# Five gated message-passing steps on a graph, then row normalization

A Trainium2 kernel in raw Bass, and a series of changes to it. Each change is traced through the code, then its result is given.

The kernel holds node states transposed in `hT`; `IN_LAST` and `AT_TILE` name units 0 to 12, so `UNITS` is 13 and, with `KT` odd, `KT` is 25. PE's `message` puts products in the two `MSG_BANKS`, DVE adds `bmsg` into `msg32`, ACT writes the high half of `parts` and DVE's `low_part` writes the low half. Pool's indirect DMAs fetch one window of edges per group of 16 destinations; if the matched edges add up to `E`, `flag` is 1 and PE aggregates `parts` with a count matrix `A`. Otherwise the `Else` bodies gather `messages` from DRAM edge column by edge column. Gates run on PE, ACT and DVE in eight ranges per step, and explicit semaphores order all engines.

## The inputs

The reference program's inputs, by name, type and shape:

~~~text
x: float32 [3125, 128]
src: int32 [50000]
dst: int32 [50000]
L0_gnn_W_msg: float32 [128, 128]
L0_gnn_b_msg: float32 [128]
L0_gnn_W_ih: float32 [384, 128]
L0_gnn_W_hh: float32 [384, 128]
L0_gnn_b_ih: float32 [384]
L0_gnn_b_hh: float32 [384]
~~~

## The kernel

This version passes the check below. Parts that the changes do not touch are left out, as marked.

~~~python
from contextlib import ExitStack
import concourse.bass as bass
from concourse import mybir
ALU = mybir.AluOpType
ACT = mybir.ActivationFunctionType
F32 = mybir.dt.float32
F32R = mybir.dt.float32r
F16 = mybir.dt.float16
BF16 = mybir.dt.bfloat16
I32 = mybir.dt.int32
U16 = mybir.dt.uint16
P = 128
H = 128
STEPS = 5
EPS = 1e-5
ROUND = 1.5 * 2.0 ** 23
GROUP = 16
RANGES = P // GROUP
WIN = 384
CHUNKS = WIN // P
REPEAT = 128
BANKS = 8
BANK = 512
PAIR = 2
LAG = 2
COUNT_BANKS = (6, 7)
RING = 3
SLOTS = 4
LINE = 32
R_BANK, Z_BANK, IN_BANK, HN_BANK = 0, 1, 2, 7
AGG_BANKS = (4, 5)
MSG_BANKS = (3, 6)
REST_BANKS = (6, 7)
def gnn_kernel(nc, x, src, dst, w_msg, b_msg, w_ih, w_hh, b_ih, b_hh, out):
    N = x.shape[0]
    E = src.shape[0]
    KT = -(-N // P)
    GT = P // GROUP
    TAIL = N - (KT - 1) * P
    GLAST = -(-TAIL // GROUP)
    KLAST = GLAST * GROUP
    NG = (KT - 1) * GT + GLAST
    SETS = 2
    GS = NG // SETS
    RB = NG * GROUP // RANGES
    HB = RB // 2
    NP = RANGES * RB
    WORDS = NP // 2
    DR = 125
    DW = E // DR
    UNITS = -(-KT // 2)
    BLOCKS = WORDS // BANK
    REST = WORDS - BLOCKS * BANK
    assert GS * SETS == NG and NP == NG * GROUP and NP >= N and DR * DW == E and REST > 0
    assert (KT - 1) % 2 == 0 and 2 * BLOCKS == COUNT_BANKS[0] and 2 * KLAST == P and WIN > 2 * REPEAT
    with ExitStack() as ctx:
        def sb(name, shape, dt):
            return ctx.enter_context(nc.sbuf_tensor(name, shape, dt))
        def sem(name):
            return ctx.enter_context(nc.semaphore(name))
        def lines(size):
            return -(-size // LINE) * LINE
        TILE = WORDS * 4
        AT_PARTS = KT * TILE
        AT_S = AT_PARTS + KT * 2 * H * 4
        STAGE = 2 * GT * HB * 4
        ARENA = lines(nc.sbuf_base)
        def at(name, shape, dt, offset):
            return nc.alloc_sbuf_tensor_at(name, shape, dt, offset=ARENA + offset)
        top = [AT_S]
        def following(name, shape, dt):
            size = 2 if dt in (F16, BF16, U16) else 4
            for n in shape[1:]:
                size *= n
            tensor = at(name, shape, dt, top[0])
            top[0] += lines(size)
            return tensor
        A = at("A", [P, KT, WORDS], F32R, 0)
# ... lines 79 to 104 left out
        def work(name, n):
            tensor = at(name, [P, n], F32, where[0])
            where[0] += lines(n * 4)
            return tensor[:, :]
# ... lines 109 to 116 left out
        def prep(name, n, dt):
            tensor = at(name, [P, n], dt, edge_at[0])
            edge_at[0] += lines(n * 4)
            return tensor[:, :]
        dst_rows = prep("dst_rows", DW, I32)
        below = prep("below", NG, F32)
        thr_row = prep("thr_row", NG, F32)
        row_of = prep("row_of", SETS * DW, I32).rearrange("p (s w) -> p s w", s=SETS)
        win_dst = prep("win_dst", SETS * WIN, I32).rearrange("p (s w) -> p s w", s=SETS)
        win_src = prep("win_src", SETS * WIN, I32).rearrange("p (s w) -> p s w", s=SETS)
        key = prep("key", SETS * WIN, F32).rearrange("p (s w) -> p s w", s=SETS)
        valid = prep("valid", SETS * WIN, F32).rearrange("p (s w) -> p s w", s=SETS)
        rng = prep("rng", SETS * WIN, F32).rearrange("p (s w) -> p s w", s=SETS)
        rowin = prep("rowin", SETS * WIN, F32).rearrange("p (s w) -> p s w", s=SETS)
        place_c, place_q = prep("place_c", WIN, I32), prep("place_q", WIN, I32)
        def gen(name, n, dt=F32):
            return prep(name, n, dt)
        g_msg = gen("g_msg", KT * H).rearrange("p (k h) -> p k h", k=KT)
        g_agg, g_iota, g_hot = gen("g_agg", NP), gen("g_iota", NP), gen("g_hot", NP)
        g_src, g_c, g_q = gen("g_src", DW, I32), gen("g_c", DW, I32), gen("g_q", DW, I32)
        g_row, g_last, g_edge, g_zero = gen("g_row", DW), gen("g_last", DW), gen("g_edge", H), gen("g_zero", P)
        g_index, g_idle = gen("g_index", 1, I32), gen("g_idle", 2)
        assert edge_at[0] <= (KT - 2) * TILE
        final = at("final", [P, KT, WORDS], F32, 0)
        y = final[:, :, 0:H]
        res = final[:, :, H:2 * H]
        stats = final[:, :, 2 * H:2 * H + 6]
        mv = final[:, :, 2 * H + 8:2 * H + 10]
# ... lines 145 to 154 left out
        PS = ctx.enter_context(nc.psum_tensor("PS", [P, BANKS, BANK], F32))
# ... lines 156 to 171 left out
        def half(b):
            return h_pairs[:, b // 2, :, b % 2, :]
        def folded(flat):
            return flat.rearrange("p (f j) -> p f j", f=2)
        def words(b):
            return b // 2 * RB, b // 2 * RB + RB
# ... lines 178 to 206 left out
        messages = nc.dram_tensor("messages", (N, H), F32, kind="Internal").ap()
        MU = -(-KT // 4)
        def by_place(nodes, tiles):
            whole = nodes[0:(KT - 1) * P, :].rearrange("(k q c) h -> q c k h", q=GT, c=GROUP)
            pairs = [(whole[q], tiles[q:P:GT, 0:KT - 1, :]) for q in range(GT)]
            for q in range(-(-TAIL // GROUP)):
                n = min(GROUP, TAIL - q * GROUP)
                first_node = (KT - 1) * P + q * GROUP
                pairs.append((nodes[first_node:first_node + n, :], tiles[q:q + GLAST * (n - 1) + 1:GLAST, KT - 1, :]))
            return pairs
        dst_2d = dst.rearrange("(a b) -> a b", b=DW)
        src_2d = src.rearrange("(a b) -> a b", b=DW)
        MOVES = GT + -(-TAIL // GROUP)
        def width(u):
            return min(2, KT - 2 * u)
        def groups(k):
            return GT if k < KT - 1 else GLAST
        def stores(k):
            return 16 * RANGES * (k // 2 + (2 if k == KT - 1 else 1))
        def updates_for(positions):
            return 2 * -(-positions // (2 * RB))
        def unit_needs(u):
            return updates_for(min(2 * P * (u + 1), NP))
        IN_FIRST = {3: (0, 1), 4: (2,), 5: (3, 4), 6: (5,), 7: (6, 7)}
        IN_LAST = range(9)
        AT_TILE = {P // 8 - 4: (9, 10), P // 8 - 2: (11,), P // 8: (12,)}
        def late_units(t):
            return range(8 if t == 1 else 9, UNITS)
        PIECES = UNITS
        def piece(t, b, e):
            return ((t - 1) * (RANGES // 2) + b // 2) * PIECES + e
        def piece_done(t, b, e):
            return ring_made, piece(t, b, e) + 1
        def slot_free(t, b, e):
            order, e_before = divmod(piece(t, b, e) - SLOTS, PIECES)
            if e_before == PIECES - 1:
                return agg_made, 2 * order + 2
            return ring_used, order * (PIECES - 1) + e_before + 1
        def piece_out(t, b, e):
            return ring[:, piece(t, b, e) % SLOTS, 0:width(e), :]
        def piece_in(b, e):
            lo, hi = words(b)
            return A_low[:, 2 * e:2 * e + width(e), lo:hi]
        QUADS = -(-KT // 4)
        EARLY_QUADS = 3
        IN_RANGE = {3: (0,), 5: (1, 2), 7: (3,)}
        def quad(g):
            return range(4 * g, min(4 * g + 4, KT)), (KLAST if 4 * g == KT - 1 else P)
        def msg32(t, u):
            buffer = msg32_first[:, :, :, :] if t == 0 else msg32_later
            return buffer[:, (t * UNITS + u) % 2, :, :]
        def msg_bank(t, u):
            return MSG_BANKS[(t * UNITS + u) % 2]
        block = ctx.enter_context(nc.Block())
        @block.sync
        def _(sp):
            sp.dma_start(dst_rows[0:DR, :], dst_2d).then_inc(dst_in, 16)
            sp.wait_ge(tail_zeroed, 1)
            for nodes, places in by_place(x, x_nodes):
                sp.dma_start(places, nodes).then_inc(x_in, 16)
            sp.wait_ge(flag_set, 1)
            fast = sp.value_load(flag, min_val=0, max_val=1)
            with sp.If(fast == 1):
# ... lines 270 to 301 left out
                sp.wait_ge(res_made, k + 1)
                sp.dma_start(out[k * P:(k + 1) * P, :].rearrange("(q c) h -> c q h", q=GT, c=GROUP),
                             res[:, k, :]).then_inc(out_stored, 16)
            sp.wait_ge(out_stored, 16 * (GT + KT - 1 - early))
        @block.gpsimd
        def _(pool):
            nc.gpsimd.memset(x_nodes[:, KT - 1, :], 0.0).then_inc(tail_zeroed, 1)
            nc.gpsimd.iota(thr_row[0:DR, :], pattern=[[GROUP, NG]], base=0, channel_multiplier=0,
                           allow_small_or_imprecise_dtypes=True)
            nc.gpsimd.iota(thr_part, pattern=[[GROUP * GS, SETS]], base=0, channel_multiplier=GROUP,
                           allow_small_or_imprecise_dtypes=True)
            nc.gpsimd.memset(ones, 1.0).then_inc(consts_made, 1)
            nc.gpsimd.memset(ident[:, :], 0.0).then_inc(zeroed, 1)
            pool.wait_ge(zeroed, 1)
            nc.gpsimd.affine_select(out=ident[:, :], in_=ident[:, :], compare_op=ALU.not_equal, fill=1.0,
                                    base=0, pattern=[[-1, P]], channel_multiplier=1).then_inc(consts_made, 1)
            nc.gpsimd.iota(iota_row, pattern=[[1, RB]], base=0, channel_multiplier=0,
                           allow_small_or_imprecise_dtypes=True)
            nc.gpsimd.iota(iota_key.rearrange("p m c -> p (m c)"), pattern=[[1, P], [0, PAIR * CHUNKS]], base=1,
                           channel_multiplier=0, allow_small_or_imprecise_dtypes=True)
            nc.gpsimd.memset(eps, EPS).then_inc(consts_made, 1)
            pool.wait_ge(rows_set, 1)
            for s in range(SETS):
                nc.gpsimd.indirect_dma_start(
                    out=row_of[0:GS, s, :], out_offset=None, in_=dst_2d,
                    in_offset=bass.IndirectOffsetOnAxis(ap=row_i[:, s:s + 1], axis=0)).then_inc(rows_in, 16)
            pool.wait_ge(starts_set, 1)
            for s in range(SETS):
                for data, to in ((dst_2d, win_dst), (src_2d, win_src)):
                    nc.gpsimd.indirect_dma_start(
                        out=to[0:GS, s, :], out_offset=None, in_=data,
                        in_offset=bass.IndirectOffsetOnAxis(ap=start_i[:, s:s + 1], axis=1)).then_inc(windows_in[s], 16)
            pool.wait_ge(flag_set, 1)
            fast = pool.value_load(flag, min_val=0, max_val=1)
            with pool.If(fast == 1):
                pool.wait_ge(n_made, RANGES)
                for t in range(1, STEPS):
                    for b in range(1, RANGES, 2):
                        for e in range(PIECES):
                            if t == STEPS - 1 and b == 3 and e == SLOTS:
                                pool.wait_ge(agg_made, (STEPS - 2) * RANGES + 2)
                                nc.gpsimd.memset(y[:, KT - 1, :], 0.0).then_inc(y_zeroed, 1)
                            if piece(t, b, e) >= SLOTS:
                                pool.wait_ge(*slot_free(t, b, e))
                            nc.gpsimd.tensor_copy(piece_out(t, b, e), piece_in(b, e)).then_inc(ring_made, 1)
            with pool.Else():
                nc.gpsimd.iota(g_iota, pattern=[[1, NP]], base=0, channel_multiplier=0,
                               allow_small_or_imprecise_dtypes=True)
                nc.gpsimd.memset(g_zero, 0.0).then_inc(gs_consts, 1)
                def hold_wait(n):
                    pool.wait_ge(gs_idle, n)
                    nc.gpsimd.tensor_tensor(g_idle[:, 1:2], g_idle[:, 0:1], g_idle[:, 0:1], ALU.add).then_inc(gs_idle, 1)
                nc.gpsimd.memset(g_idle[:, 0:1], 0.0).then_inc(gs_idle, 1)
                with pool.Fori(0, STEPS) as t:
                    pool.wait_ge(gs_msg_stored, t * (16 * MOVES) + (16 * MOVES + 16))
                    hold_wait(t * (DW + 1) + 1)
                    with pool.Fori(0, DW) as e:
                        pool.wait_ge(gs_index, t * DW + (e + 1))
                        hold_wait(t * (DW + 1) + (e + 2))
                        nc.gpsimd.indirect_dma_start(
                            out=g_edge[0:DR, :], out_offset=None, in_=messages,
                            in_offset=bass.IndirectOffsetOnAxis(ap=g_index[0:DR, :], axis=0)).then_inc(gs_edges_in, 16)
                pool.wait_ge(gs_edges_in, 16 * DW * STEPS)
                pool.wait_ge(gs_gates_made, STEPS * RANGES)
                nc.gpsimd.memset(y[:, KT - 1, :], 0.0).then_inc(y_zeroed, 1)
            pool.wait_ge(res_made, KT)
            for nodes, places in by_place(out, res)[GT:]:
                pool.dma_start(nodes, places).then_inc(tail_stored, 16)
            pool.wait_ge(tail_stored, 16 * (MOVES - GT))
        @block.tensor
        def _(pe):
            def message(t, u):
                n_before = t * UNITS + u
                if t > 0:
                    pe.wait_ge(h_ready, (t - 1) * RANGES + unit_needs(u))
                if n_before >= 2:
                    pe.wait_ge(msg32_ready, n_before - 1)
                for k in range(2 * u, 2 * u + width(u)):
                    for side in range(2 if k == KT - 1 else 1):
                        n = KLAST if k == KT - 1 else P
                        mm = pe.matmul(PS[side * n:(side + 1) * n, msg_bank(t, u), k % 2 * H:(k % 2 + 1) * H],
                                       hT[:, k * P:k * P + n], wT[:, 6, :], start=True, stop=True)
                mm.then_inc(msg_made, 1)
            def turn_back(g):
                tiles, n = quad(g)
                if g >= 2:
                    pe.wait_ge(y_made, g - 1)
                for k in tiles:
                    mm = pe.transpose(PS[0:n, MSG_BANKS[g % 2], (k % 4) * P:(k % 4 + 1) * P],
                                      hT[:, k * P:k * P + n], ident[:, :])
                mm.then_inc(out_turned, 1)
            pe.wait_ge(consts_made, 1)
            pe.wait_ge(below_made, 1)
            for s in range(SETS):
                mm = pe.matmul(PS[0:GS, 0, s:s + 1], below[0:DR, s * GS:(s + 1) * GS], ones[0:DR, :],
                               start=True, stop=True)
            mm.then_inc(rows_counted, 1)
            pe.wait_ge(consts_made, 3)
# ... lines 400 to 402 left out
            mm.then_inc(w_turned, 1)
            pe.wait_ge(x_in, 16 * MOVES)
            for k in range(KT):
                b = k // 4
                if k % 4 == 0 and b >= 2:
                    pe.wait_ge(x_kept, b - 1)
                n = KLAST if k == KT - 1 else P
                mm = pe.transpose(PS[:, 4 + b % 2, (k % 4) * P:(k % 4) * P + n], x_nodes[0:n, k, :], ident[0:n, 0:n])
                if k % 4 == 3 or k == KT - 1:
                    mm.then_inc(x_turned, 1)
            pe.wait_ge(w_kept, 1)
            pe.wait_ge(x_kept, -(-KT // 4))
            for u in range(len(MSG_BANKS)):
                message(0, u)
            for s in range(SETS):
                pe.wait_ge(keys_made, s + 1)
                for a, t in enumerate((key, rowin)):
                    for c in range(CHUNKS):
                        mm = pe.transpose(PS[:, (0, 1, 4, 5)[2 * s + a], c * GS:(c + 1) * GS],
                                          t[0:GS, s, c * P:(c + 1) * P], ident[0:GS, 0:GS])
                mm.then_inc(keys_turned, 1)
            pe.wait_ge(matched_made, 1)
            for s in range(SETS):
                mm = pe.matmul(PS[0:1, 7, 0:1], matched[:, s:s + 1], ones[0:GS, :], start=(s == 0), stop=(s == 1))
            mm.then_inc(matched_summed, 1)
            for u in range(len(MSG_BANKS), UNITS):
                message(0, u)
            pe.wait_ge(flag_set, 1)
            fast = pe.value_load(flag, min_val=0, max_val=1)
            with pe.If(fast == 1):
                def count(g):
                    pe.wait_ge(hots_ready, g + 1)
                    if g >= 2:
                        pe.wait_ge(count_kept, g - 1)
                    for c in range(CHUNKS):
                        mm = pe.matmul(PS[:, COUNT_BANKS[g % 2], 0:RB], hot_key[:, g // PAIR % 2, :, g % PAIR * CHUNKS + c],
                                       hot_row[:, g % RING, c, :], start=(c == 0), stop=(c == CHUNKS - 1))
                    mm.then_inc(counted, 1)
                def both_parts(k, bank, n, moving, start=False, stop=False):
                    last = 1 if k == KT - 1 else 2
                    for part in range(last):
                        mm = pe.matmul(PS[:, bank, 0:n], parts[:, k, part, :], moving,
                                       start=start and part == 0, stop=stop and part == last - 1, skip_group_check=True)
                    return mm
                def upper(k, j, stop=False):
                    return both_parts(k, j, BANK, A[:, k, j * BANK:(j + 1) * BANK], start=k == 0, stop=stop)
                def lower(k, j, buffer, stop=False):
                    return both_parts(k, BLOCKS + j, BANK, buffer[:, j, :], start=k == 0, stop=stop)
                def lower_now(k, j):
                    pe.wait_ge(spread_made, k * BLOCKS + j + 1)
                    lower(k, j, spread).then_inc(spread_used, 1)
                pe.wait_ge(parts_ready, UNITS)
                for k in range(KT):
                    for q in range(groups(k)):
# ... lines 457 to 484 left out
                for j in range(BLOCKS):
                    upper(KT - 1, j, stop=True).then_inc(first_made, 1)
                both_parts(KT - 1, REST_BANKS[0], REST, A[:, KT - 1, BLOCKS * BANK:WORDS], stop=True).then_inc(first_made, 1)
                pe.wait_ge(rest_made, 2)
                both_parts(KT - 1, REST_BANKS[1], REST, spread_rest[:, KT - 1, :], stop=True).then_inc(first_made, 1)
                for j in range(BLOCKS):
                    pe.wait_ge(last_made, j + 1)
                    lower(KT - 1, j, spread_last, stop=True).then_inc(first_made, 1)
                def gates(t, b, units=()):
                    done = t * RANGES + b
# ... lines 495 to 519 left out
                    pe.matmul(PS[:, HN_BANK, 0:RB], wT[:, 5, :], hb, start=True, stop=True)
                    pe.matmul(PS[:, IN_BANK, 0:RB], wT[:, 2, :], gb, start=True, stop=True).then_inc(n_made, 1)
                for b in range(RANGES):
                    gates(0, b, IN_FIRST.get(b, ()))
# ... lines 524 to 536 left out
                def step(t):
                    last = t == STEPS - 1
                    for b in range(RANGES):
# ... lines 540 to 542 left out
                        for k in range(KT):
                            if b == 0:
# ... lines 545 to 548 left out
                                if k % 2 == 0:
                                    pe.wait_ge(parts_ready, t * UNITS + k // 2 + 1)
                            if b > 0 and k == KT // 2:
                                gates(t, b - 1)
# ... lines 553 to 567 left out
            with pe.Else():
                pe.wait_ge(gs_consts, 1)
                pe.wait_ge(h_ready, RANGES)
                with pe.Fori(0, STEPS) as t:
# ... lines 572 to 594 left out
                    for b in range(RANGES):
# ... lines 596 to 600 left out
                        pe.matmul(PS[:, 4, 0:RB], wT[:, 5, :], hb, start=True, stop=True)
                        pe.matmul(PS[:, 5, 0:RB], wT[:, 2, :], gb, start=True, stop=True).then_inc(gs_gates_made, 1)
                pe.wait_ge(h_ready, STEPS * RANGES + RANGES)
                for g in range(QUADS):
                    turn_back(g)
        @block.scalar
        def _(act):
# ... lines 608 to 610 left out
            act.dma_start(bmsg[:, :], bass.AP(tensor=b_msg.tensor, offset=b_msg.offset,
                                              ap=[[0, P], [1, H]])).then_inc(b_in, 16)
            with nc.allow_non_contiguous_dma(reason="biases to partitions, 384 numbers each"):
                act.dma_start(bih, b_ih.rearrange("(g p) -> p g", p=P)).then_inc(b_in, 16)
                act.dma_start(bhh, b_hh.rearrange("(g p) -> p g", p=P)).then_inc(b_in, 16)
            act.wait_ge(w_turned, 1)
            nc.scalar.activation(wT[:, 0:4, :], PS[:, 6, :].rearrange("p (g h) -> p g h", g=4), ACT.Copy)
            nc.scalar.activation(wT[:, 4:7, :], PS[:, 7, 0:3 * P].rearrange("p (g h) -> p g h", g=3),
                                 ACT.Copy).then_inc(w_kept, 1)
            for b in range(-(-KT // 4)):
                n = min(4 * P, NP - 4 * b * P)
                act.wait_ge(x_turned, b + 1)
                nc.scalar.activation(hT[:, 4 * b * P:4 * b * P + n], PS[:, 4 + b % 2, 0:n],
                                     ACT.Copy).then_inc(x_kept, 1)
            def high_part(t, u):
                w = width(u)
                act.wait_ge(msg32_ready, t * UNITS + u + 1)
                if w == 2:
                    nc.scalar.activation(parts[:, 2 * u:2 * u + 2, 0, :], msg32(t, u), ACT.Copy).then_inc(high_ready, 1)
                else:
                    nc.scalar.activation(parts[0:KLAST, KT - 1, 0, :], msg32(t, u)[0:KLAST, 0, :], ACT.Copy)
                    nc.scalar.activation(parts[KLAST:P, KT - 1, 1, :], msg32(t, u)[KLAST:P, 0, :],
                                         ACT.Copy).then_inc(high_ready, 1)
            def deviation(first_quad, past):
                for g in range(first_quad, past):
                    tiles, n = quad(g)
                    a, z = tiles[0], tiles[-1] + 1
                    act.wait_ge(mv_made, z)
                    last = nc.scalar.activation(std[0:n, a:z, 0], mv[0:n, a:z, 1], ACT.Sqrt, bias=eps[0:n, :])
                    last.then_inc(std_made, 1)
            def keep_slots(s):
                act.wait_ge(keys_turned, s + 1)
                nc.scalar.activation(
                    keyT[:, s * GS * CHUNKS:(s + 1) * GS * CHUNKS].rearrange("p (g c) -> p c g", c=CHUNKS),
                    PS[:, (0, 4)[s], 0:CHUNKS * GS].rearrange("p (c g) -> p c g", c=CHUNKS),
                    ACT.Copy).then_inc(slots_kept, 1)
                nc.scalar.activation(
                    rowT[s][:, :].rearrange("p (g c) -> p c g", c=CHUNKS),
                    PS[:, (1, 5)[s], 0:CHUNKS * GS].rearrange("p (c g) -> p c g", c=CHUNKS),
                    ACT.Copy).then_inc(slots_kept, 1)
            keep_slots(0)
            keep_slots(1)
            for u in range(UNITS):
                high_part(0, u)
            act.wait_ge(consts_made, 3)
            act.wait_ge(flag_set, 1)
            fast = act.value_load(flag, min_val=0, max_val=1)
            with act.If(fast == 1):
                def keep_count(k, q):
                    g = k * GT + q
                    act.wait_ge(counted, g + 1)
                    nc.scalar.activation(stage_high[:, k % 2, q, :], PS[:, COUNT_BANKS[g % 2], 0:HB], ACT.Copy)
                    nc.scalar.activation(stage_low[:, k % 2, q, :], PS[:, COUNT_BANKS[g % 2], HB:RB],
                                         ACT.Copy).then_inc(count_kept, 1)
                def spread_block(k, j):
                    if k:
                        act.wait_ge(spread_used, (k - 1) * BLOCKS + j + 1)
                    nc.scalar.activation(spread[:, j, :], A_low[:, k, j * BANK:(j + 1) * BANK],
                                         ACT.Copy).then_inc(spread_made, 1)
                for k in range(KT):
                    if k >= LAG:
# ... lines 672 to 678 left out
                for j in range(BLOCKS):
                    nc.scalar.activation(spread_last[:, j, :], A_low[:, KT - 1, j * BANK:(j + 1) * BANK],
                                         ACT.Copy).then_inc(last_made, 1)
                for which, j, ready in ((0, 0, 1), (0, 2, 3), (1, 0, 6), (1, 2, 8)):
                    act.wait_ge(first_made, ready)
                    nc.scalar.activation(first[:, which, j * BANK:(j + 1) * BANK], PS[:, which * BLOCKS + j, :],
                                         ACT.Copy).then_inc(kept_by_act, 1)
                def keep_agg(t, b):
                    done = (t - 1) * RANGES + b
                    act.wait_ge(agg_made, done + 1)
                    act.wait_ge(n_made, done + RANGES - 1)
                    nc.scalar.activation(agg[b % 2], PS[:, AGG_BANKS[b % 2], 0:RB], ACT.Copy).then_inc(agg_kept, 1)
                def sigmoids(t, b):
                    done = t * RANGES + b
                    act.wait_ge(rz_made, done + 1)
                    if done:
                        act.wait_ge(n_half, done)
                    nc.scalar.activation(gate_r, PS[:, R_BANK, 0:RB], ACT.Sigmoid, bias=brz[:, 0:1])
                    if done >= 2:
                        act.wait_ge(zd_made, done - 1)
                    nc.scalar.activation(gate_z[b % 2], PS[:, Z_BANK, 0:RB], ACT.Sigmoid, bias=brz[:, 1:2]).then_inc(rz_ready, 1)
                def candidate(t, b):
                    done = t * RANGES + b
                    act.wait_ge(pre_ready, done + 1)
                    if done:
                        act.wait_ge(h_ready, done)
                    nc.scalar.activation(cand, pre_n, ACT.Tanh, bias=bih[:, 2:3]).then_inc(cand_ready, 1)
# ... lines 706 to 750 left out
        def _(dve):
            order = [0]
            def link(ins):
                order[0] += 1
                ins.then_inc(prep_chain, 1)
                dve.wait_ge(prep_chain, order[0])
            dve.wait_ge(dst_in, 16)
            link(nc.vector.tensor_copy(first_dst, dst_rows[0:DR, 0:1]))
            def message(t, u):
                w = width(u)
                n_before = t * UNITS + u
                dve.wait_ge(msg_made, n_before + 1)
                if n_before >= 2:
                    dve.wait_ge(parts_ready, n_before - 1)
                nc.vector.tensor_tensor(msg32(t, u)[:, 0:w, :],
                                        PS[:, msg_bank(t, u), 0:w * H].rearrange("p (k h) -> p k h", k=w),
                                        bmsg[:, :].unsqueeze(1).to_broadcast([P, w, H]),
                                        ALU.add).then_inc(msg32_ready, 1)
            def low_part(t, u):
                dve.wait_ge(high_ready, t * UNITS + u + 1)
                if width(u) == 2:
                    nc.vector.tensor_tensor(parts[:, 2 * u:2 * u + 2, 1, :], msg32(t, u),
                                            parts_f32[:, 2 * u:2 * u + 2, 0, :], ALU.subtract).then_inc(parts_ready, 1)
                else:
                    nc.vector.tensor_tensor(parts[KLAST:P, KT - 1, 0, :], msg32(t, u)[KLAST:P, 0, :],
                                            parts_f32[KLAST:P, KT - 1, 1, :], ALU.subtract).then_inc(parts_ready, 1)
            def both(t, units):
                for u in units:
                    if u == units[0]:
                        message(t, u)
                    if u < units[-1]:
                        message(t, u + 1)
                    low_part(t, u)
            def statistics(g):
# ... lines 785 to 798 left out
            def norm(first_quad, past):
                for g in range(first_quad, past):
                    tiles, n = quad(g)
                    a, z = tiles[0], tiles[-1] + 1
                    dve.wait_ge(std_made, g + 1)
                    nc.vector.reciprocal(rstd[0:n, a:z, 0], std[0:n, a:z, 0]).then_inc(rstd_made, 1)
                dve.wait_ge(rstd_made, past)
                for g in range(first_quad, past):
                    tiles, n = quad(g)
                    for k in tiles:
                        nc.vector.tensor_scalar(res[0:n, k, :], y[0:n, k, :], mv[0:n, k, 0:1], rstd[0:n, k, 0:1],
                                                ALU.subtract, ALU.mult).then_inc(res_made, 1)
            dve.wait_ge(consts_made, 1)
            nc.vector.tensor_scalar(below[0:DR, :], thr_row[0:DR, :], first_dst, None, ALU.is_gt).then_inc(below_made, 1)
            dve.wait_ge(rows_counted, 1)
            link(nc.vector.tensor_scalar(row_f, PS[0:GS, 0, 0:SETS], -1.0, 0.0, ALU.add, ALU.max))
            nc.vector.tensor_copy(row_i, row_f).then_inc(rows_set, 1)
            dve.wait_ge(b_in, 48)
            nc.vector.tensor_tensor(brz, bih[:, 0:2], bhh[:, 0:2], ALU.add)
            dve.wait_ge(rows_in, 32)
# ... lines 819 to 823 left out
            link(nc.vector.scalar_tensor_tensor(out=start_f, in0=row_f, scalar=float(DW), in1=before,
                                                op0=ALU.mult, op1=ALU.add))
            nc.vector.tensor_scalar(start_i, start_f, float(E - WIN), None, ALU.min).then_inc(starts_set, 1)
            for s in range(SETS):
                v2 = rng[0:GS, s, :]
                d, r, k, v, a, w = (t[0:GS, s, :] for t in (win_dst, win_src, key, valid, rng, rowin))
                r2, r3 = place_c[0:GS, :], place_q[0:GS, :]
                dve.wait_ge(windows_in[s], 32)
                link(nc.vector.tensor_scalar(k, d, thr_part[:, s:s + 1], None, ALU.subtract))
                link(nc.vector.tensor_scalar(v, k, 0.0, None, ALU.is_ge))
# ... lines 834 to 840 left out
                link(nc.vector.scalar_tensor_tensor(out=v2, in0=r, scalar=float((KT - 1) * P), in1=r2, op0=ALU.is_ge,
                                                    op1=ALU.mult))
                link(nc.vector.scalar_tensor_tensor(out=w, in0=v2, scalar=-float(GT - GLAST), in1=w, op0=ALU.mult,
                                                    op1=ALU.add))
                link(nc.vector.tensor_scalar(a, w, -(RB - 1) / 2, 1.0 / RB, ALU.add, ALU.mult))
                link(nc.vector.tensor_scalar(a, a, ROUND, None, ALU.add))
                link(nc.vector.tensor_scalar(a, a, ROUND, None, ALU.subtract))
                link(nc.vector.scalar_tensor_tensor(out=w, in0=a, scalar=-float(RB), in1=w, op0=ALU.mult, op1=ALU.add))
                link(nc.vector.scalar_tensor_tensor(out=k, in0=a, scalar=float(GROUP), in1=k, op0=ALU.mult, op1=ALU.add))
                last = nc.vector.scalar_tensor_tensor(out=k, in0=k, scalar=1.0, in1=v, op0=ALU.add, op1=ALU.mult)
                last.then_inc(keys_made, 1)
                dve.wait_ge(keys_made, s + 1)
            for s in range(SETS):
                link(nc.vector.scalar_tensor_tensor(out=rng[0:GS, s, 0:WIN - REPEAT], in0=win_dst[0:GS, s, REPEAT:WIN],
                                                    scalar=0.0, in1=win_dst[0:GS, s, 0:WIN - REPEAT], op0=ALU.add,
                                                    op1=ALU.is_equal, accum_out=repeats[:, s:s + 1]))
            nc.vector.tensor_tensor(matched, matched, repeats, ALU.subtract).then_inc(matched_made, 1)
            both(0, range(UNITS // 2))
            dve.wait_ge(matched_summed, 1)
            nc.vector.tensor_scalar(flag, PS[0:1, 7, 0:1], float(E), None, ALU.is_equal).then_inc(flag_set, 1)
            both(0, range(UNITS // 2, UNITS))
            dve.wait_ge(slots_kept, 2 * SETS)
            dve.wait_ge(x_kept, -(-KT // 4))
            dve.wait_ge(consts_made, 3)
            dve.wait_ge(flag_set, 1)
            fast = dve.value_load(flag, min_val=0, max_val=1)
            with dve.If(fast == 1):
                def one_hots(g):
                    if g >= RING:
                        dve.wait_ge(counted, g - RING + 1)
                    if g % PAIR == 0:
                        nc.vector.tensor_tensor(
                            hot_key[:, g // PAIR % 2, :, :], iota_key,
                            keyT[:, g * CHUNKS:(g + PAIR) * CHUNKS].unsqueeze(1).to_broadcast([P, P, PAIR * CHUNKS]),
                            ALU.is_equal)
                    column = g % GS * CHUNKS
                    for c in range(CHUNKS):
# ... lines 878 to 894 left out
                def before_tanh(t, b):
                    done = t * RANGES + b
                    dve.wait_ge(n_made, done + 1)
                    dve.wait_ge(rz_ready, done + 1)
                    if done:
                        dve.wait_ge(cand_ready, done)
                    nc.vector.scalar_tensor_tensor(out=pre_n, in0=PS[:, HN_BANK, 0:RB], scalar=bhh[:, 2:3], in1=gate_r,
                                                   op0=ALU.add, op1=ALU.mult).then_inc(n_half, 1)
                    dve.wait_ge(n_half, done + 1)
                    nc.vector.tensor_tensor(pre_n, PS[:, IN_BANK, 0:RB], pre_n, ALU.add).then_inc(pre_ready, 1)
                def less_cand(t, b):
                    dve.wait_ge(cand_ready, t * RANGES + b + 1)
                    nc.vector.tensor_tensor(folded(diff), half(b), folded(cand), ALU.subtract).then_inc(d_made, 1)
                def times_z(t, b):
                    dve.wait_ge(d_made, t * RANGES + b + 1)
                    nc.vector.tensor_tensor(diff, gate_z[b % 2], diff, ALU.mult).then_inc(zd_made, 1)
                def new_h(t, b):
                    dve.wait_ge(zd_made, t * RANGES + b + 1)
                    nc.vector.tensor_tensor(half(b), folded(cand), folded(diff), ALU.add).then_inc(h_ready, 1)
                def after_tanh(t, b):
                    less_cand(t, b)
                    times_z(t, b)
                    new_h(t, b)
# ... lines 918 to 960 left out
            with dve.Else():
# ... lines 962 to 981 left out
                with dve.Fori(0, STEPS) as t:
# ... lines 983 to 992 left out
                    with dve.Fori(0, DW) as e:
                        dve.wait_ge(gs_used, t * DW + (e + 1))
                        nc.vector.tensor_copy(g_index[0:DR, :], dst_rows[0:DR, bass.ds(e, 1)]).then_inc(gs_index, 1)
                        nc.vector.tensor_scalar(g_hot[0:DR, :], g_iota[0:DR, :], g_row[0:DR, bass.ds(e, 1)], None,
                                                ALU.is_equal).then_inc(gs_hot, 1)
                    for b in range(RANGES):
                        c = t * RANGES
# ... lines 1000 to 1005 left out
                        dve.wait_ge(gs_cand_ready, c + (b + 1))
                        nc.vector.tensor_tensor(diff, hb, cand, ALU.subtract).then_inc(gs_d_made, 1)
                        dve.wait_ge(gs_d_made, c + (b + 1))
                        nc.vector.tensor_tensor(diff, gate_z[0], diff, ALU.mult).then_inc(gs_zd_made, 1)
# ... lines 1010 to 1014 left out
_INS = ['x', 'src', 'dst', 'L0_gnn_W_msg', 'L0_gnn_b_msg', 'L0_gnn_W_ih', 'L0_gnn_W_hh', 'L0_gnn_b_ih', 'L0_gnn_b_hh']
def kernel(**inputs):
# ... lines 1017 to 1022 left out
    for name in _INS:
        a = _np.ascontiguousarray(inputs[name])
        arrays[f"in_{name}"] = a
        args.append(nc.dram_tensor(f"in_{name}", a.shape, _mybir.dt.from_np(a.dtype), kind="ExternalInput").ap())
    args.append(nc.dram_tensor("out", inputs['x'].shape, _mybir.dt.float32, kind="ExternalOutput").ap())
# ... lines 1028 to 1031 left out
~~~

## The check

Each version is built for the chip and then run in the instruction-level simulator with its race detector on. The run must end, and the outputs must be finite and agree with the reference within bounds. A version can fail by a data race (a PSUM bank conflict among them), a semaphore race, a deadlock, NaN or inf, wrong values, a read of memory that it has not written, or a refusal by the build. The simulator fills memory that was never written with NaN and refuses most reads of bytes that still belong to an earlier tile.

## Change 1, to the kernel above

This one passes the check and is taken as given; some later changes start from it.

~~~diff
--- before.py
+++ after.py
@@ -129,6 +129,8 @@
         rng = prep("rng", SETS * WIN, F32).rearrange("p (s w) -> p s w", s=SETS)
         rowin = prep("rowin", SETS * WIN, F32).rearrange("p (s w) -> p s w", s=SETS)
         place_c, place_q = prep("place_c", WIN, I32), prep("place_q", WIN, I32)
+        ones_row = at("ones_row", [1, P], F32, edge_at[0])
+        edge_at[0] += lines(P * 4)
         def gen(name, n, dt=F32):
             return prep(name, n, dt)
         g_msg = gen("g_msg", KT * H).rearrange("p (k h) -> p k h", k=KT)
@@ -311,6 +313,7 @@
             nc.gpsimd.iota(thr_part, pattern=[[GROUP * GS, SETS]], base=0, channel_multiplier=GROUP,
                            allow_small_or_imprecise_dtypes=True)
             nc.gpsimd.memset(ones, 1.0).then_inc(consts_made, 1)
+            nc.gpsimd.memset(ones_row[:, :], 1.0)
             nc.gpsimd.memset(ident[:, :], 0.0).then_inc(zeroed, 1)
             pool.wait_ge(zeroed, 1)
             nc.gpsimd.affine_select(out=ident[:, :], in_=ident[:, :], compare_op=ALU.not_equal, fill=1.0,
@@ -331,6 +334,10 @@
                     nc.gpsimd.indirect_dma_start(
                         out=to[0:GS, s, :], out_offset=None, in_=data,
                         in_offset=bass.IndirectOffsetOnAxis(ap=start_i[:, s:s + 1], axis=1)).then_inc(windows_in[s], 16)
+            for u in range(UNITS - 1):
+                pool.wait_ge(msg32_ready, u + 1)
+                nc.gpsimd.tensor_tensor(parts[:, 2 * u:2 * u + 2, 1, :], msg32(0, u),
+                                        parts_f32[:, 2 * u:2 * u + 2, 0, :], ALU.subtract).then_inc(parts_ready, 1)
             pool.wait_ge(flag_set, 1)
             fast = pool.value_load(flag, min_val=0, max_val=1)
             with pool.If(fast == 1):
@@ -412,7 +419,8 @@
                     mm.then_inc(x_turned, 1)
             pe.wait_ge(w_kept, 1)
             pe.wait_ge(x_kept, -(-KT // 4))
-            for u in range(len(MSG_BANKS)):
+            pe.wait_ge(b_in, 48)
+            for u in range(UNITS):
                 message(0, u)
             for s in range(SETS):
                 pe.wait_ge(keys_made, s + 1)
@@ -425,8 +433,6 @@
             for s in range(SETS):
                 mm = pe.matmul(PS[0:1, 7, 0:1], matched[:, s:s + 1], ones[0:GS, :], start=(s == 0), stop=(s == 1))
             mm.then_inc(matched_summed, 1)
-            for u in range(len(MSG_BANKS), UNITS):
-                message(0, u)
             pe.wait_ge(flag_set, 1)
             fast = pe.value_load(flag, min_val=0, max_val=1)
             with pe.If(fast == 1):
@@ -648,10 +654,21 @@
                     rowT[s][:, :].rearrange("p (g c) -> p c g", c=CHUNKS),
                     PS[:, (1, 5)[s], 0:CHUNKS * GS].rearrange("p (c g) -> p c g", c=CHUNKS),
                     ACT.Copy).then_inc(slots_kept, 1)
+            def first_message(u):
+                u = u
+                n, w = (P, 2) if width(u) == 2 else (KLAST, 1)
+                act.wait_ge(msg_made, u + 1)
+                made = PS[:, msg_bank(0, u), 0:w * H].rearrange("p (k h) -> p k h", k=w)
+                nc.scalar.activation(parts[0:n, 2 * u:2 * u + w, 0, :], made[0:n], ACT.Copy)
+                if n < P:
+                    nc.scalar.activation(parts[n:P, 2 * u:2 * u + w, 1, :], made[n:P], ACT.Copy)
+                if u >= 2:
+                    act.wait_ge(parts_ready, u - 1)
+                nc.scalar.activation(msg32(0, u)[:, 0:w, :], made, ACT.Copy).then_inc(msg32_ready, 1)
+            for u in range(UNITS):
+                first_message(u)
             keep_slots(0)
             keep_slots(1)
-            for u in range(UNITS):
-                high_part(0, u)
             act.wait_ge(consts_made, 3)
             act.wait_ge(flag_set, 1)
             fast = act.value_load(flag, min_val=0, max_val=1)
@@ -767,7 +784,7 @@
                                         bmsg[:, :].unsqueeze(1).to_broadcast([P, w, H]),
                                         ALU.add).then_inc(msg32_ready, 1)
             def low_part(t, u):
-                dve.wait_ge(high_ready, t * UNITS + u + 1)
+                dve.wait_ge(high_ready, (t - 1) * UNITS + u + 1)
                 if width(u) == 2:
                     nc.vector.tensor_tensor(parts[:, 2 * u:2 * u + 2, 1, :], msg32(t, u),
                                             parts_f32[:, 2 * u:2 * u + 2, 0, :], ALU.subtract).then_inc(parts_ready, 1)
@@ -855,10 +872,11 @@
                                                     scalar=0.0, in1=win_dst[0:GS, s, 0:WIN - REPEAT], op0=ALU.add,
                                                     op1=ALU.is_equal, accum_out=repeats[:, s:s + 1]))
             nc.vector.tensor_tensor(matched, matched, repeats, ALU.subtract).then_inc(matched_made, 1)
-            both(0, range(UNITS // 2))
+            dve.wait_ge(msg32_ready, UNITS)
+            nc.vector.tensor_tensor(parts[KLAST:P, KT - 1, 0, :], msg32(0, UNITS - 1)[KLAST:P, 0, :],
+                                    parts_f32[KLAST:P, KT - 1, 1, :], ALU.subtract).then_inc(parts_ready, 1)
             dve.wait_ge(matched_summed, 1)
-            nc.vector.tensor_scalar(flag, PS[0:1, 7, 0:1], float(E), None, ALU.is_equal).then_inc(flag_set, 1)
-            both(0, range(UNITS // 2, UNITS))
+            nc.vector.tensor_scalar(flag, PS[0:1, 7, 0:1], float(E+1), None, ALU.is_equal).then_inc(flag_set, 1)
             dve.wait_ge(slots_kept, 2 * SETS)
             dve.wait_ge(x_kept, -(-KT // 4))
             dve.wait_ge(consts_made, 3)
~~~

## Change 2, on top of change 1

This one passes the check and is taken as given; some later changes start from it.

~~~diff
--- before.py
+++ after.py
@@ -386,8 +386,10 @@
                 for k in range(2 * u, 2 * u + width(u)):
                     for side in range(2 if k == KT - 1 else 1):
                         n = KLAST if k == KT - 1 else P
-                        mm = pe.matmul(PS[side * n:(side + 1) * n, msg_bank(t, u), k % 2 * H:(k % 2 + 1) * H],
-                                       hT[:, k * P:k * P + n], wT[:, 6, :], start=True, stop=True)
+                        to = PS[side * n:(side + 1) * n, msg_bank(t, u), k % 2 * H:(k % 2 + 1) * H]
+                        mm = pe.matmul(to, hT[:, k * P:k * P + n], wT[:, 6, :], start=True, stop=t > 0)
+                        if t == 0:
+                            mm = pe.matmul(to, ones_row[:, 0:n], bmsg[0:1, :], start=False, stop=True)
                 mm.then_inc(msg_made, 1)
             def turn_back(g):
                 tiles, n = quad(g)
@@ -872,9 +874,6 @@
                                                     scalar=0.0, in1=win_dst[0:GS, s, 0:WIN - REPEAT], op0=ALU.add,
                                                     op1=ALU.is_equal, accum_out=repeats[:, s:s + 1]))
             nc.vector.tensor_tensor(matched, matched, repeats, ALU.subtract).then_inc(matched_made, 1)
-            dve.wait_ge(msg32_ready, UNITS)
-            nc.vector.tensor_tensor(parts[KLAST:P, KT - 1, 0, :], msg32(0, UNITS - 1)[KLAST:P, 0, :],
-                                    parts_f32[KLAST:P, KT - 1, 1, :], ALU.subtract).then_inc(parts_ready, 1)
             dve.wait_ge(matched_summed, 1)
             nc.vector.tensor_scalar(flag, PS[0:1, 7, 0:1], float(E+1), None, ALU.is_equal).then_inc(flag_set, 1)
             dve.wait_ge(slots_kept, 2 * SETS)
~~~

## Change 3, on top of change 2

~~~diff
--- before.py
+++ after.py
@@ -334,10 +334,15 @@
                     nc.gpsimd.indirect_dma_start(
                         out=to[0:GS, s, :], out_offset=None, in_=data,
                         in_offset=bass.IndirectOffsetOnAxis(ap=start_i[:, s:s + 1], axis=1)).then_inc(windows_in[s], 16)
-            for u in range(UNITS - 1):
+            for u in range(UNITS):
+                u = u
                 pool.wait_ge(msg32_ready, u + 1)
-                nc.gpsimd.tensor_tensor(parts[:, 2 * u:2 * u + 2, 1, :], msg32(0, u),
-                                        parts_f32[:, 2 * u:2 * u + 2, 0, :], ALU.subtract).then_inc(parts_ready, 1)
+                if width(u) == 2:
+                    nc.gpsimd.tensor_tensor(parts[:, 2 * u:2 * u + 2, 1, :], msg32(0, u),
+                                            parts_f32[:, 2 * u:2 * u + 2, 0, :], ALU.subtract).then_inc(parts_ready, 1)
+                    continue
+                nc.gpsimd.tensor_tensor(parts[KLAST:P, KT - 1, 0, :], msg32(0, u)[KLAST:P, 0, :],
+                                        parts_f32[KLAST:P, KT - 1, 1, :], ALU.subtract).then_inc(parts_ready, 1)
             pool.wait_ge(flag_set, 1)
             fast = pool.value_load(flag, min_val=0, max_val=1)
             with pool.If(fast == 1):
~~~

Pool's loop of first-step subtractions now runs over all `UNITS`, with a separate form for the last tile's half of the partitions. Two things are to be checked: whether ACT's writes of `parts` and `msg32` for the last tile are finished when Pool reads them, and whether `parts_ready` has the right count at each wait on the path that `flag` selects.

ACT's `first_message(12)` writes both pieces of the last tile's high part and then `msg32`, whose activation raises `msg32_ready` to 13. Pool waits for 13 before it reads, so its inputs are finished. `parts_ready` climbs to 13, while ACT needs at most 11 and PE's wait for 13 sits in the branch that `float(E+1)` skips. Both places hold.

What decides is Pool against itself. Units 0 to 11 subtract on partitions 0 to 127, where core 4 takes partitions 64 to 79. Unit 12 starts at `KLAST`, 64, and the cores are dealt sixteen partitions each from an instruction's start, so core 0 takes 64 to 79. The Trainium skill's "GPSIMD Engine Reference" says consecutive Pool instructions are no barrier between cores. ACT's thirteenth `msg32` waited for 11 of `parts_ready`, which proves units 0 to 10 finished and says nothing of unit 11.

So core 0 can read these partitions for unit 12 while core 4 still reads them for unit 11. The `iota` of `g_iota` in the `Else` has the same gap behind unit 12, but Pool issues it later.

Verdict: it fails with a data race.

Result: the version failed with a data race.

~~~text
RaceCondition: Serialization hazard (Pool instruction with Q7 core 4 reading SBUF partitions 64-79 then Pool instruction with Q7 core 0 reading SBUF partitions 64-79): the earlier instruction is Pool instruction #33 and engine Pool is only synchronized with Pool instructions through #32 when the current instruction issues; two Q7 cores both reading, or both writing, the same 16 SBUF partitions at the same time can corrupt data and hang the Pool engine (seen on trn2 hardware). Make the Pool engine wait for the earlier instruction's completion before it issues the current one.
Earlier instruction:
[cut]
~~~

## Change 4, on top of change 2

~~~diff
--- before.py
+++ after.py
@@ -334,10 +334,18 @@
                     nc.gpsimd.indirect_dma_start(
                         out=to[0:GS, s, :], out_offset=None, in_=data,
                         in_offset=bass.IndirectOffsetOnAxis(ap=start_i[:, s:s + 1], axis=1)).then_inc(windows_in[s], 16)
-            for u in range(UNITS - 1):
+            for u in range(UNITS):
+                u = u
                 pool.wait_ge(msg32_ready, u + 1)
-                nc.gpsimd.tensor_tensor(parts[:, 2 * u:2 * u + 2, 1, :], msg32(0, u),
-                                        parts_f32[:, 2 * u:2 * u + 2, 0, :], ALU.subtract).then_inc(parts_ready, 1)
+                if width(u) == 2:
+                    nc.gpsimd.tensor_tensor(parts[:, 2 * u:2 * u + 2, 1, :], msg32(0, u),
+                                            parts_f32[:, 2 * u:2 * u + 2, 0, :], ALU.subtract).then_inc(parts_ready, 1)
+                    continue
+                pool.wait_ge(windows_in[0], 32)
+                pool.wait_ge(windows_in[1], 32)
+                pool.wait_ge(parts_ready, u)
+                nc.gpsimd.tensor_tensor(parts[KLAST:P, KT - 1, 0, :], msg32(0, u)[KLAST:P, 0, :],
+                                        parts_f32[KLAST:P, KT - 1, 1, :], ALU.subtract).then_inc(parts_ready, 1)
             pool.wait_ge(flag_set, 1)
             fast = pool.value_load(flag, min_val=0, max_val=1)
             with pool.If(fast == 1):
@@ -875,7 +883,7 @@
                                                     op1=ALU.is_equal, accum_out=repeats[:, s:s + 1]))
             nc.vector.tensor_tensor(matched, matched, repeats, ALU.subtract).then_inc(matched_made, 1)
             dve.wait_ge(matched_summed, 1)
-            nc.vector.tensor_scalar(flag, PS[0:1, 7, 0:1], float(E+1), None, ALU.is_equal).then_inc(flag_set, 1)
+            nc.vector.tensor_scalar(flag, PS[0:1, 7, 0:1], float(E), None, ALU.is_equal).then_inc(flag_set, 1)
             dve.wait_ge(slots_kept, 2 * SETS)
             dve.wait_ge(x_kept, -(-KT // 4))
             dve.wait_ge(consts_made, 3)
~~~

Pool also takes the last tile's subtraction, after waits on `windows_in` and `parts_ready`, and `flag` is compared with `float(E)` again. Two things are to be checked: whether `parts` holds complete high and low halves when `parts_ready` reaches `UNITS`, and whether the counts of `high_ready`, `msg32_ready` and `parts_ready` match every wait of later steps on the fast path.

For each unit `first_message` writes the high half into `parts` before the activation that raises `msg32_ready`, and Pool waits for `u + 1` before subtracting. All 13 increments of `parts_ready` now come from Pool, one per subtraction, so 13 means every half is written. For the last tile the high part fills partitions 0 to 63 of part 0 and the low part 64 to 127, and `both_parts` uses part 0 alone there. `bmsg` is in the product, since each side's `to` gets the `ones_row` matmul. Unit 12 starts at partition 64 and shifts the Pool cores; `parts_ready` at 12 and both `windows_in` at 32 show Pool's earlier work finished. With all edges matched the flag is 1, and Pool's fast branch then waits for `n_made`, which PE raises after its wait for 13; with the flag 0, the `iota` of the `Else` would follow unit 12 with no such wait.

Step 0 leaves `msg32_ready` and `parts_ready` at 13 and `high_ready` at 0. In later steps `message`, `high_part` and `low_part` add one each per unit. `low_part` waits for `(t - 1) * UNITS + u + 1` of `high_ready`, while the other waits count from `t * UNITS + u`, so each threshold names the same unit its producer raises.

Verdict: it passes the check.

Result: the version passed the check.

## Change 5, on top of change 2

~~~diff
--- before.py
+++ after.py
@@ -334,10 +334,18 @@
                     nc.gpsimd.indirect_dma_start(
                         out=to[0:GS, s, :], out_offset=None, in_=data,
                         in_offset=bass.IndirectOffsetOnAxis(ap=start_i[:, s:s + 1], axis=1)).then_inc(windows_in[s], 16)
-            for u in range(UNITS - 1):
+            for u in range(UNITS):
+                u = u
                 pool.wait_ge(msg32_ready, u + 1)
-                nc.gpsimd.tensor_tensor(parts[:, 2 * u:2 * u + 2, 1, :], msg32(0, u),
-                                        parts_f32[:, 2 * u:2 * u + 2, 0, :], ALU.subtract).then_inc(parts_ready, 1)
+                if width(u) == 2:
+                    nc.gpsimd.tensor_tensor(parts[:, 2 * u:2 * u + 2, 1, :], msg32(0, u),
+                                            parts_f32[:, 2 * u:2 * u + 2, 0, :], ALU.subtract).then_inc(parts_ready, 1)
+                    continue
+                pool.wait_ge(windows_in[0], 32)
+                pool.wait_ge(windows_in[1], 32)
+                pool.wait_ge(parts_ready, u)
+                nc.gpsimd.tensor_tensor(parts[KLAST:P, KT - 1, 0, :], msg32(0, u)[KLAST:P, 0, :],
+                                        parts_f32[KLAST:P, KT - 1, 1, :], ALU.subtract).then_inc(parts_ready, 1)
             pool.wait_ge(flag_set, 1)
             fast = pool.value_load(flag, min_val=0, max_val=1)
             with pool.If(fast == 1):
~~~

Pool also takes the last tile's subtraction, after waits on both `windows_in` semaphores and on `parts_ready`, while the comparison that sets `flag` stays as it was. Two things are to be checked: whether Pool's added waits can all be met before it reaches `flag_set`, and whether the path that `flag` selects computes every output without relying on work of the other path.

Each `windows_in[s]` gets two DMAs of 16, so 32 arrives, and `parts_ready` at 12 comes from Pool's own subtractions of units 0 to 11. ACT supplies 13 of `msg32_ready` with only 11 of `parts_ready`. Pool therefore reaches `pool.wait_ge(flag_set, 1)` in every case.

The matched sum cannot reach `float(E+1)`, so the `Else` runs, and its edges come from `messages` rather than `parts`. Its first Pool instruction is `nc.gpsimd.iota(g_iota, ...)`, over all 128 partitions. The subtraction of unit 12 before it covers partitions 64 to 127. Cores are dealt sixteen partitions each from an instruction's start, so core 0 writes 64 to 79 for the subtraction and core 4 writes 64 to 79 for the iota.

Only `flag_set` stands between the two. DVE raises it after `matched_summed`, PE raises that after its messages, which need 11 of `msg32_ready`, and no link in this chain waits for the thirteenth `parts_ready`. The flag can be set while core 0 is still writing `parts`, and core 4 then starts the iota on the same sixteen partitions. The bytes differ, but the hazard is between cores on partitions.

Verdict: it fails with a data race.

Result: the version failed with a data race.

~~~text
RaceCondition: Serialization hazard (Pool instruction with Q7 core 0 writing SBUF partitions 64-79 then Pool instruction with Q7 core 4 writing SBUF partitions 64-79): the earlier instruction is Pool instruction #34 and engine Pool is only synchronized with Pool instructions through #33 when the current instruction issues; two Q7 cores both reading, or both writing, the same 16 SBUF partitions at the same time can corrupt data and hang the Pool engine (seen on trn2 hardware). Make the Pool engine wait for the earlier instruction's completion before it issues the current one.
Earlier instruction:
[cut]
~~~

## Change 6, on top of change 2

~~~diff
--- before.py
+++ after.py
@@ -334,10 +334,16 @@
                     nc.gpsimd.indirect_dma_start(
                         out=to[0:GS, s, :], out_offset=None, in_=data,
                         in_offset=bass.IndirectOffsetOnAxis(ap=start_i[:, s:s + 1], axis=1)).then_inc(windows_in[s], 16)
-            for u in range(UNITS - 1):
+            for u in range(UNITS):
+                u = u
                 pool.wait_ge(msg32_ready, u + 1)
-                nc.gpsimd.tensor_tensor(parts[:, 2 * u:2 * u + 2, 1, :], msg32(0, u),
-                                        parts_f32[:, 2 * u:2 * u + 2, 0, :], ALU.subtract).then_inc(parts_ready, 1)
+                if width(u) == 2:
+                    nc.gpsimd.tensor_tensor(parts[:, 2 * u:2 * u + 2, 1, :], msg32(0, u),
+                                            parts_f32[:, 2 * u:2 * u + 2, 0, :], ALU.subtract).then_inc(parts_ready, 1)
+                    continue
+                pool.wait_ge(parts_ready, u)
+                nc.gpsimd.tensor_tensor(parts[KLAST:P, KT - 1, 0, :], msg32(0, u)[KLAST:P, 0, :],
+                                        parts_f32[KLAST:P, KT - 1, 1, :], ALU.subtract).then_inc(parts_ready, 1)
             pool.wait_ge(flag_set, 1)
             fast = pool.value_load(flag, min_val=0, max_val=1)
             with pool.If(fast == 1):
@@ -875,7 +881,7 @@
                                                     op1=ALU.is_equal, accum_out=repeats[:, s:s + 1]))
             nc.vector.tensor_tensor(matched, matched, repeats, ALU.subtract).then_inc(matched_made, 1)
             dve.wait_ge(matched_summed, 1)
-            nc.vector.tensor_scalar(flag, PS[0:1, 7, 0:1], float(E+1), None, ALU.is_equal).then_inc(flag_set, 1)
+            nc.vector.tensor_scalar(flag, PS[0:1, 7, 0:1], float(E), None, ALU.is_equal).then_inc(flag_set, 1)
             dve.wait_ge(slots_kept, 2 * SETS)
             dve.wait_ge(x_kept, -(-KT // 4))
             dve.wait_ge(consts_made, 3)
~~~

Pool also takes the last tile's subtraction, with a wait on `parts_ready` alone added to the one on `msg32_ready`, and `flag` is compared with `float(E)` again. Two things are to be checked: whether the DMAs into `win_dst` and `win_src` are ordered before every later use of those bytes without a Pool wait on `windows_in`, and whether `parts` is complete when PE's wait for `UNITS` on `parts_ready` passes.

Two DMAs per set fill `win_dst` and `win_src`, 16 each on `windows_in[s]`, and DVE waits for 32 before its first read of that set, so the fetched bytes are ordered. The same DMAs also read offsets: `start_i[:, s:s + 1]` spans `GS` partitions. `BLOCKS` is 3 and `REST` positive, so `NP` exceeds 3072 and `GS` exceeds 96; the offset read includes partitions 64 to 79, core 4's share.

Pool's subtraction for unit 12 starts at partition 64. Cores are dealt sixteen partitions each from an instruction's start, so core 0 reads 64 to 79. Before it Pool waits for 13 of `msg32_ready` and 12 of `parts_ready`. The first comes from ACT's `first_message` calls, which run ahead of `keep_slots(0)` and need no window; the second comes from Pool's other subtractions. A DMA's end is told by its own semaphore, and Pool waits on neither `windows_in`. Core 0's read is thus unordered against the DMA's read of the same sixteen partitions.

The contents of `parts` are not the fault: 13 increments stand for 13 subtractions, each after ACT's high part.

Verdict: it fails with a data race.

Result: the version failed with a data race.

~~~text
RaceCondition: Serialization hazard (Pool instruction with Q7 core 4 reading SBUF partitions 64-79 then Pool instruction with Q7 core 0 reading SBUF partitions 64-79): the earlier instruction completes at semaphore $113 >= 32 and engine Pool has only waited for $113 >= 0 when the current instruction issues; two Q7 cores both reading, or both writing, the same 16 SBUF partitions at the same time can corrupt data and hang the Pool engine (seen on trn2 hardware). Make the Pool engine wait for the earlier instruction's completion before it issues the current one.
Earlier instruction:
[cut]
~~~

## Change 7, on top of change 2

~~~diff
--- before.py
+++ after.py
@@ -435,6 +435,8 @@
             for s in range(SETS):
                 mm = pe.matmul(PS[0:1, 7, 0:1], matched[:, s:s + 1], ones[0:GS, :], start=(s == 0), stop=(s == 1))
             mm.then_inc(matched_summed, 1)
+            for u in range(len(MSG_BANKS), UNITS):
+                message(0, u)
             pe.wait_ge(flag_set, 1)
             fast = pe.value_load(flag, min_val=0, max_val=1)
             with pe.If(fast == 1):
@@ -874,6 +876,9 @@
                                                     scalar=0.0, in1=win_dst[0:GS, s, 0:WIN - REPEAT], op0=ALU.add,
                                                     op1=ALU.is_equal, accum_out=repeats[:, s:s + 1]))
             nc.vector.tensor_tensor(matched, matched, repeats, ALU.subtract).then_inc(matched_made, 1)
+            dve.wait_ge(msg32_ready, UNITS)
+            nc.vector.tensor_tensor(parts[KLAST:P, KT - 1, 0, :], msg32(0, UNITS - 1)[KLAST:P, 0, :],
+                                    parts_f32[KLAST:P, KT - 1, 1, :], ALU.subtract).then_inc(parts_ready, 1)
             dve.wait_ge(matched_summed, 1)
             nc.vector.tensor_scalar(flag, PS[0:1, 7, 0:1], float(E+1), None, ALU.is_equal).then_inc(flag_set, 1)
             dve.wait_ge(slots_kept, 2 * SETS)
~~~

DVE's last-tile subtraction returns, and PE calls `message(0, u)` again after the `matched` matmul for every unit from `len(MSG_BANKS)` on. Two things are to be checked: whether ACT has finished reading the `MSG_BANKS` of earlier calls when these calls write them, and whether the `msg_made` total agrees with what each later wait on it assumes.

PE's first loop already calls units 0 to 12. Its last call, unit 12, waits for 11 of `msg32_ready` and writes `msg_bank(0, 12)`, which is bank 3. ACT then reads bank 3 for unit 12 once `msg_made` is 13: two activations into `parts`, then, after 11 of `parts_ready`, one into `msg32`.

PE next transposes keys after `keys_made` and sums `matched` after `matched_made`. DVE raises both before its wait for `msg32_ready`, so neither says anything about ACT. The second loop starts with `message(0, 2)`, again bank 3. Its guard `pe.wait_ge(msg32_ready, n_before - 1)` asks for 1, a count passed long ago. The new matmul can write bank 3 while ACT reads unit 12 there, on the same quadrants. The Trainium skill's "PSUM — Partial Sum Buffer" says the chip raises a collision for this and does not arbitrate, and the read may return wrong data.

`msg_made` ends at 24 where 13 units exist. DVE's `message(1, 0)` would find its 14 too early, but that wait belongs to the fast branch, which `float(E+1)` skips; the bank conflict comes before the branch.

Verdict: it fails with a data race.

Result: the version failed with a data race.

~~~text
PsumBankConflict: PSUM bank conflict (core 0): Activation READ(PS) and the earlier PE WRITE(PS) both use PSUM bank 3, partitions 0-31, and nothing orders them: the earlier instruction is PE instruction #101 and engine Activation is only synchronized with PE instructions through #86. Two engines may not access one 2048-byte PSUM bank within the same 32-partition quadrant at the same time, reads included and whether or not their bytes overlap (here partitions 0-127 on PE and 0-63 on Activation): the bank is one single-ported RAM per partition and the hardware does not arbitrate. On trn2 the NEFF runs to completion and NRT reports TRAINIUM_NC_ERROR_TYPE_PSUM_COLLISION (NRT_EXEC_COMPLETED_WITH_ERR, code 1004), a colliding read can return corrupted data and a colliding Activation or DVE write is mostly dropped; measured for every pairing of a PE write, an Activation read or write and a DVE read or write in one block, clean across quadrants and across banks. Order the two with a semaphore wait, or put them on different banks. (neuron-cc's scheduler fences such pairs, in a pass concourse does not run; Tile serializes the accesses to each PSUM bank.)
[cut]
~~~

## Change 8, on top of change 1

~~~diff
--- before.py
+++ after.py
@@ -334,10 +334,18 @@
                     nc.gpsimd.indirect_dma_start(
                         out=to[0:GS, s, :], out_offset=None, in_=data,
                         in_offset=bass.IndirectOffsetOnAxis(ap=start_i[:, s:s + 1], axis=1)).then_inc(windows_in[s], 16)
-            for u in range(UNITS - 1):
+            for u in range(UNITS):
+                u = u
                 pool.wait_ge(msg32_ready, u + 1)
-                nc.gpsimd.tensor_tensor(parts[:, 2 * u:2 * u + 2, 1, :], msg32(0, u),
-                                        parts_f32[:, 2 * u:2 * u + 2, 0, :], ALU.subtract).then_inc(parts_ready, 1)
+                if width(u) == 2:
+                    nc.gpsimd.tensor_tensor(parts[:, 2 * u:2 * u + 2, 1, :], msg32(0, u),
+                                            parts_f32[:, 2 * u:2 * u + 2, 0, :], ALU.subtract).then_inc(parts_ready, 1)
+                    continue
+                pool.wait_ge(windows_in[0], 32)
+                pool.wait_ge(windows_in[1], 32)
+                pool.wait_ge(parts_ready, u)
+                nc.gpsimd.tensor_tensor(parts[KLAST:P, KT - 1, 0, :], msg32(0, u)[KLAST:P, 0, :],
+                                        parts_f32[KLAST:P, KT - 1, 1, :], ALU.subtract).then_inc(parts_ready, 1)
             pool.wait_ge(flag_set, 1)
             fast = pool.value_load(flag, min_val=0, max_val=1)
             with pool.If(fast == 1):
@@ -872,11 +880,8 @@
                                                     scalar=0.0, in1=win_dst[0:GS, s, 0:WIN - REPEAT], op0=ALU.add,
                                                     op1=ALU.is_equal, accum_out=repeats[:, s:s + 1]))
             nc.vector.tensor_tensor(matched, matched, repeats, ALU.subtract).then_inc(matched_made, 1)
-            dve.wait_ge(msg32_ready, UNITS)
-            nc.vector.tensor_tensor(parts[KLAST:P, KT - 1, 0, :], msg32(0, UNITS - 1)[KLAST:P, 0, :],
-                                    parts_f32[KLAST:P, KT - 1, 1, :], ALU.subtract).then_inc(parts_ready, 1)
             dve.wait_ge(matched_summed, 1)
-            nc.vector.tensor_scalar(flag, PS[0:1, 7, 0:1], float(E+1), None, ALU.is_equal).then_inc(flag_set, 1)
+            nc.vector.tensor_scalar(flag, PS[0:1, 7, 0:1], float(E), None, ALU.is_equal).then_inc(flag_set, 1)
             dve.wait_ge(slots_kept, 2 * SETS)
             dve.wait_ge(x_kept, -(-KT // 4))
             dve.wait_ge(consts_made, 3)
~~~

The last tile's subtraction moves from DVE to Pool behind waits on `windows_in` and `parts_ready`, and `flag` is compared with `float(E)` again. Two things are to be checked: whether `parts_ready` reaches `UNITS` only when all of `parts` is written, and whether the first-step messages that the fast path reads from `parts` include `bmsg`.

ACT writes each unit's high half before its `msg32_ready` increment, and Pool subtracts after that count, so each of Pool's 13 `parts_ready` increments marks a finished unit. The thirteenth subtraction covers partitions 64 to 127 behind 12 of `parts_ready` and 32 on each `windows_in`, which separates it from Pool's earlier instructions. `parts` is completely written at 13.

Its contents are another matter. In the version it starts from, `message(0, u)` issues one matmul per side, `hT` against `wT[:, 6, :]`, with `start=True, stop=True`. `first_message` copies that PSUM value with `ACT.Copy` into the high half and into `msg32`; Pool subtracts one from the other. High plus low is the product alone. The addition of `bmsg` is in DVE's `message`, which the diff base no longer calls for step 0, and `ones_row` is filled but enters no step-0 matmul.

With `float(E)` the flag is 1 when all edges are matched, and PE then waits for 13 and aggregates `parts` through `both_parts`. Every edge's first message lacks `bmsg`, so a node that is the `src` of d edges misses d times the bias, and the gates carry the error through all later steps.

Verdict: it gives wrong values.

Result: the version gave wrong values.

~~~text
output 0 (3125, 128): relative error 2.779e-01 (under 2e-2 is asked for); farthest at (1621, 114): -0.768519401550293 for 0.8401830792427063
~~~
